# A change to a kernel

A Trainium2 kernel in raw Bass. Each change is traced through the code before it is run; then its result is given, and at the end why.

## The inputs

From the reference program:

~~~python
kernel_name = 'mk_seq_postln_d1_jaxref_r8_218c4b'
~~~

The reference program's inputs, by name, type and shape:

~~~text
L0_attn_x: float32 [16, 256, 128]
L0_attn_ln0_w: float32 [128]
L0_attn_ln0_b: float32 [128]
L0_attn_ln1_w: float32 [128]
L0_attn_ln1_b: float32 [128]
L0_attn_ln2_w: float32 [128]
L0_attn_ln2_b: float32 [128]
L0_attn_time_decay: float32 [128]
L0_attn_time_first: float32 [128]
L0_attn_tmk: float32 [128]
L0_attn_tmv: float32 [128]
L0_attn_tmr: float32 [128]
L0_attn_Wk: float32 [128, 128]
L0_attn_Wv: float32 [128, 128]
L0_attn_Wr: float32 [128, 128]
L0_attn_Wo: float32 [128, 128]
L0_attn_cmk: float32 [128]
L0_attn_cmr: float32 [128]
L0_attn_Wfk: float32 [512, 128]
L0_attn_Wfr: float32 [128, 128]
L0_attn_Wfv: float32 [128, 512]
L0_ffn_Ws1: float32 [128, 512]
L0_ffn_bs1: float32 [512]
L0_ffn_Ws2: float32 [256, 128]
L0_ffn_bs2: float32 [128]
L0_ffn_We1: float32 [12, 128, 768]
L0_ffn_be1: float32 [12, 768]
L0_ffn_We2: float32 [12, 384, 128]
L0_ffn_be2: float32 [12, 128]
L0_ffn_Wr: float32 [128, 12]
L0_ffn_br: float32 [12]
~~~

## The kernel

This version passes the check below. Parts that the changes do not touch are left out, as marked.

~~~python
import concourse.bass as bass
from concourse import mybir
from contextlib import ExitStack
def build(nc, x, out, vecs, rows, sqw, wfk, wfv, wrt, ws1, ws2, we1, we2, be1, be2, bs2):
    F32, BF16 = mybir.dt.float32, mybir.dt.bfloat16
    I32, U32 = mybir.dt.int32, mybir.dt.uint32
    ALU = mybir.AluOpType
    ACT = mybir.ActivationFunctionType
    AX = mybir.AxisListType
    ds = bass.ds
    B, T, C = x.shape
    P = 128
    N = B * T
    NT = N // P
    CT = 4
    CH = NT // CT
    W = CT * P
    SQ = W // T
    E = we1.shape[0]
    HR = we2.shape[1]
    HK = HR // P
    H1 = 2 * HR
    HF = wfk.shape[1] // P
    HS = ws2.shape[0] // P
    K = 2
    SLOTS = K * N
    TILES = (SLOTS + E * (P - 1)) // P
    U = 5
    XB, YO = 2 * U, 2 * U
    assert TILES % U == 0
    RW = C + 8
    CODE, SECOND, DW, TOKEN, W0 = range(C, C + 5)
    REGION = N + P
    UNUSED = TILES - SLOTS // P
    PADS = E + UNUSED
    EX = E + 1
    EPS, NEG, TAU = 1e-5, -1e38, 1.5
    BATCH = ((0, 2), (2, 4), (4, 6), (6, 8))
    BT = 2 * CT
    FIRST_NORMS = ((0, 1), (1, 2), (2, 4), (4, 6), (6, 8))
    LATE = BATCH[-1][0] * CT * K
    AHEAD = -(-(LATE * P - E * (P - 1)) // P) // U * U
    LISTS = ((0, AHEAD), (AHEAD, TILES))
    SP_PADS = 7
    PRE = 1
    x_v = x.rearrange("b t c -> (b t) c").rearrange("(n p) c -> p n c", p=P)
    out_v = out.rearrange("b t c -> (b t) c").rearrange("(n p) c -> p n c", p=P)
    dispatch = nc.dram_tensor("dispatched_rows", (E * REGION + UNUSED * P, RW), F32, kind="Internal").ap()
    unused_v = dispatch[E * REGION:, :].rearrange("(i p) c -> p i c", p=P)
    pad_rows = nc.dram_tensor("pad_rows", (E * P, RW), F32, kind="Internal").ap()
    pad_rows_v = pad_rows.rearrange("(i p) c -> p i c", p=P)
    routed = nc.dram_tensor("routed_rows", (SLOTS + PADS * P, C), F32, kind="Internal").ap()
    routed_v = routed[0:SLOTS, :].rearrange("(n p t k) c -> p n t k c", p=P, k=K, t=CT)
    ctx = ExitStack()
    with ctx:
        def sb(name, shape, dt=F32):
            return ctx.enter_context(nc.sbuf_tensor(name, shape, dt))
        def sem(name):
            return ctx.enter_context(nc.semaphore(name))
        rows_all = sb("rows_all", [P, NT, RW])
        x_all = rows_all[:, :, 0:C]
        x0_all = sb("x0_all", [P, NT, C])
        xnT_all = sb("xnT_all", [P, N])
        flat = x0_all[:, :, :].rearrange("p n c -> p (n c)")
        zero_row = x0_all[:, NT - 1, :]
        pad_cols = x0_all[:, NT - CT:NT - 1, :].rearrange("p n c -> p (n c)")[:, 0:PADS * (RW - C)].rearrange("p (i c) -> p i c", c=RW - C)
        we1_sb = sb("we1_sb", [P, E, H1])
        we2_sb = sb("we2_sb", [P, E, HK, C])
        y_both = we1_sb[:, :, :].rearrange("p e h -> p (e h)")[:, 0:NT * K * C].rearrange("p (n k c) -> p n k c", k=K, c=C)
        sq_sb = sb("sq_sb", [P, 5, C])
        mixa = sb("mixa", [P, 3, C])
        mixb = sb("mixb", [P, 3, C])
        wfk_sb = sb("wfk_sb", [P, HF * P])
        wfv_sb = sb("wfv_sb", [P, HF, C])
        wrt_sb = sb("wrt_sb", [P, E])
        ws1_sb = sb("ws1_sb", [P, 2 * HS * P])
        ws2_sb = sb("ws2_sb", [P, HS, C])
        NV = vecs.shape[1]
        v_sb = sb("v_sb", [P, NV])
        LN1W, LN1B, LN2W, LN2B, DECAY, FIRST, TMK, TMV, TMR, CMK, CMR, BS1 = range(12)
        bs2_col = sb("bs2_col", [P, C // P])
        be1_sb = sb("be1_sb", [E, H1])
        ones_row = sb("ones_row", [1, E])
        of_expert = sb("of_expert", [EX, TILES])
        tile_bias = sb("tile_bias", [P, H1 // P, TILES])
        rows_sb = sb("rows_sb", [P, 2 * C + E])
        ln0w, ln0b, br_sb = rows_sb[:, 0:C], rows_sb[:, C:2 * C], rows_sb[:, 2 * C:2 * C + E]
        mix2 = sb("mix2", [P, 2, C])
        dec = sb("dec", [P, 10])
        cmk_rest, ln2w_cmk, ln2b_cmk = dec[:, 6:7], dec[:, 7:8], dec[:, 8:9]
        def col(n):
            return v_sb[:, n:n + 1]
        ident = sb("ident", [P, P])
        ones_bf = sb("ones_bf", [P, P], BF16)
        upper = sb("upper", [P, P], BF16)
        lane_i = sb("lane_i", [P, P], I32)
        lane_f = sb("lane_f", [P, P])
        part_i = sb("part_i", [P, 1], I32)
        part_f = sb("part_f", [P, 1])
        token_i = sb("token_i", [P, NT], I32)
        pad_i = sb("pad_i", [P, PADS], I32)
        base_i = sb("base_i", [P, E], I32)
        base_tile = sb("base_tile", [P, E])
        run = sb("run", [P, E])
        ntl = sb("ntl", [P, EX])
        low_p = sb("low_p", [P, 1])
        word_c = sb("word_c", [P, 1])
        code_c = sb("code_c", [P, 1])
        code_b = sb("code_b", [EX, P])
        keep_first = sb("keep_first", [P, E])
        keep_i = sb("keep_i", [P, E], I32)
        ones_ex = sb("ones_ex", [P, EX])
        eq = sb("eq", [P, BT, E])
        pick = [sb(f"pick{k}", [P, BT, E]) for k in range(K)]
        lg2 = sb("lg2", [P, BT, E])
        sel = sb("sel", [P, BT + 1, E], BF16)
        top = [sb(f"top{k}", [P, BT]) for k in range(K)]
        which = sb("which", [P, BT])
        fall = sb("fall", [P, BT])
        slot = sb("slot", [P, K, BT])
        slot_i = sb("slot_i", [P, K, NT], U32)
        half = sb("half", [P, 2 * CT])
        eps4 = sb("eps4", [P, 2 * CT])
        minus4 = sb("minus4", [P, CT])
# ... lines 125 to 145 left out
        BITS = (E - 1).bit_length()
        SPAN = U + 1
        assert SPAN * BITS <= 24
        places = sb("places", [1, SPAN])
        owner_at = sb("owner_at", [1, GROUPS, SPAN])
        packed_f = sb("packed_f", [1, GROUPS])
        packed = sb("packed", [1, GROUPS], I32)
        block_buffers = ExitStack()
        def tmp(name, shape, dt=F32):
            return block_buffers.enter_context(nc.sbuf_tensor(name, shape, dt))
        z0 = tmp("z0", [P, CT, C])
        z0w = tmp("z0w", [P, CT, C])
        z1 = tmp("z1", [P, CT, C])
        hT = tmp("hT", [P, SQ, T + 1])
        bst = {n: tmp(f"bst{n}", [P, CT, 6]) for n in "123"}
        bst0 = [tmp(f"bst0_{m}", [P, CT, 6]) for m in range(2)]
        mv = {n: tmp(f"mv{n}", [P, CT, 3]) for n in "12"}
        mv["0"] = tmp("mv0", [P, NT, 3])
        mv["3"] = tmp("mv3", [P, CT, 2])
        both = {n: tmp(f"both{n}", [P, CT, 2]) for n in "12"}
        both["0"] = tmp("both0", [P, NT, 2])
        veps = {n: tmp(f"veps{n}", [P, CT]) for n in "123"}
        veps["0"] = tmp("veps0", [P, NT])
        negm3 = tmp("negm3", [P, CT])
        rstd = {n: tmp(f"rstd{n}", [P, CT]) for n in "123"}
        rstd["0"] = tmp("rstd0", [P, NT])
        nmr3 = tmp("nmr3", [P, CT])
        pp = tmp("pp", [P, SQ, T + 1])
        ab = tmp("ab", [P, 2, SQ, T + 1])
        lead = tmp("lead", [P, W])
        e_plus = tmp("e_plus", [P, 2, W])
        e_minus = tmp("e_minus", [P, 2, W])
        old_in_state, new_in_output = e_plus[:, 0, :], e_plus[:, 1, :]
        new_in_state, old_in_output = e_minus[:, 0, :], e_minus[:, 1, :]
        e2v = tmp("e2v", [P, W])
        new_v = tmp("new_v", [P, W])
        nd = tmp("nd", [P, 2, W])
        th = tmp("th", [P, W])
        rec = tmp("rec", [P, W])
        yT = tmp("yT", [P, W])
        x1c = tmp("x1c", [P, CT, C])
        z2 = tmp("z2", [P, CT, C])
        h2T = tmp("h2T", [P, SQ, T + 1])
        h2k = tmp("h2k", [P, SQ, T])
        xk2 = tmp("xk2", [P, W])
        kf = tmp("kf", [P, HF, W])
        th2 = tmp("th2", [P, W])
        s13 = tmp("s13", [P, CT, C])
        x3c = tmp("x3c", [P, CT, C])
        block_buffers.close()
        be2_all = sb("be2_all", [P, E * C])
        after_hT = sb("after_hT", [P, SQ, T + 1])
        DB = 4
        other = [sb(f"other{b}", [P, U]) for b in range(DB)]
        moved = [sb(f"moved{b}", [P, U, 2]) for b in range(DB)]
        goes = [sb(f"goes{b}", [P, U, 2]) for b in range(DB)]
        goes_to = [sb(f"goes_to{b}", [P, U], U32) for b in range(DB)]
        xg = [flat[:, m * RW:(m + 1) * RW] for m in range(XB)]
        xT = [sb(f"xT{m}", [P, P]) for m in range(U)]
        gl = [sb(f"gl{b}", [P, HR]) for b in range(2)]
        UA = 3
        actT = [sb(f"actT{m}", [P, HR]) for m in range(UA)]
        yo = [sb(f"yo{m}", [P, C]) for m in range(YO)]
        wb = [sb(f"wb{m}", [P, C]) for m in range(2)]
        w1 = [sb(f"w1_{m}", [P, H1]) for m in range(U)]
        fo = [x0_all[:, c * CT:(c + 1) * CT, :] for c in range(CH)]
        fst = [sb(f"fst{c}", [P, CT, 6]) for c in range(CH)]
        fmv = [sb(f"fmv{c}", [P, CT, 2]) for c in range(CH)]
        fve = [sb(f"fve{c}", [P, CT]) for c in range(CH)]
        fne = [sb(f"fne{c}", [P, CT]) for c in range(CH)]
        frs = [sb(f"frs{c}", [P, CT]) for c in range(CH)]
        fnm = [sb(f"fnm{c}", [P, CT]) for c in range(CH)]
        banks = [ctx.enter_context(nc.psum_tensor(f"bank{i}", [P, 512], F32)) for i in range(8)]
        pk, pv, pr, pT, pf0, pf1, pkv, po = banks
        pf = (pf0, pf1)
        s = {}
        for n in ("w_loaded vs_loaded z0_first z1_first hT_first x0_steps rows_loaded turned_sign mix_w_ready consts pool_consts edges scaled "
                  "bn0 bn1 bn2 bn3 pow0 pow1 pow2 pow3 nmr0 nmr1 nmr2 nmr3 "
                  "z0_ready z0w_ready x0_ready z1_ready hT_psum hT_ready k_ready v_ready r_ready "
                  "pp_ready delta_ready gaps_ready exp_ready ev_ready states_ready rec_ready s13_ready y_half nd_ready den_half den_ready th_ready yT_ready "
# ... lines 226 to 232 stand in the diff
                  "code_ready bias_psum bias_ready owner_ready own_ready goes_step goes_ready "
                  "sh_gate sh_up sh_gelu sh_act sh_out sh_taken "
                  "xT_psum xT_ready gate_ready up_ready gelu_ready act_ready y_ready yo_ready "
                  "fin_sum fin_stats fin_ready fin_pow fin_nmr fin_out").split():
            s2[n] = sem("e_" + n)
        x_loaded = [sem(f"x_loaded{c}") for c in range(CH)]
        x_loaded2 = [sem(f"x_loaded2_{m}") for m in range(XB)]
        scattered = [sem(f"scattered{m}") for m in range(YO)]
        w1_loaded = [sem(f"w1_loaded{m}") for m in range(U)]
        y_loaded = [sem(f"y_loaded{m}") for m in range(CH)]
        stored = sem("stored")
        LAST_B = len(BATCH) - 1
        ps_g, ps_a = banks[0:HK], [banks[3], banks[5], banks[6]]
        ps_y, ps_x = po, pf0
        EARLY = 2
        sh_y, ps_tell = (po, po) + (pf0, po) * (CH // 2 - 2) + (pT, po), pf1
        def up_bank(c, j):
            return pr if j and c >= EARLY else pk
        def gate_bank(c, j):
            return pkv if j and c >= EARLY else pv
        fin = [banks[c][:, :].rearrange("p (n c) -> p n c", c=C) for c in range(CH)]
        def after2(eng, name, count):
            if not (isinstance(count, int) and count <= 0):
                eng.wait_ge(name if not isinstance(name, str) else s2[name], count)
        def attention_sync(sp):
            def load_x(c):
                sp.dma_start(x_all[:, c * CT:(c + 1) * CT, :], x_v[:, c * CT:(c + 1) * CT, :]).then_inc(x_loaded[c], 16)
            load_x(0)
            sp.dma_start(rows_sb[:, :], rows.partition_broadcast(P)).then_inc(s["rows_loaded"], 16)
            load_x(1)
            sp.dma_start(v_sb[:, :], vecs).then_inc(s["vs_loaded"], 16)
            sp.dma_start(sq_sb[:, :, :], sqw.rearrange("s p c -> p s c")).then_inc(s["vs_loaded"], 16)
            load_x(2)
            load_x(3)
            sp.dma_start(wfk_sb[:, :], wfk).then_inc(s["w_loaded"], 16)
            sp.dma_start(wfv_sb[:, :, :], wfv.rearrange("(j p) c -> p j c", p=P)).then_inc(s["w_loaded"], 16)
            sp.dma_start(wrt_sb[:, :], wrt).then_inc(s["w_loaded"], 16)
            for c in range(4, CH):
                load_x(c)
            sp.wait_ge(s["pads_built"], 1)
            for to, lo, hi in ((pad_rows_v, 0, E), (unused_v, E, PADS)):
                sp.dma_start(to[:, :, 0:C], zero_row.unsqueeze(1).to_broadcast([P, hi - lo, C])).then_inc(s["pads_written"], 16)
                sp.dma_start(to[:, :, C:RW], pad_cols[:, lo:hi, :]).then_inc(s["pads_written"], 16)
            sp.dma_start(bs2_col[:, :], bs2.rearrange("(p a) -> p a", a=C // P)).then_inc(s["bias_loaded"], 16)
            for to, of in ((be1_sb[:, :], be1),
                           (ws1_sb[:, :], ws1), (ws2_sb[:, :, :], ws2.rearrange("(j p) c -> p j c", p=P)),
                           (we1_sb[:, :, :], we1.rearrange("e d h -> d e h")),
                           (we2_sb[:, :, :, :], we2.rearrange("e (j p) c -> p e j c", p=P))):
                sp.dma_start(to, of).then_inc(s["expert_w_loaded"], 16)
        def after(eng, name, count):
            if not (isinstance(count, int) and count <= 0):
                eng.wait_ge(s[name], count)
        def over(ap, n):
            return ap.unsqueeze(2).to_broadcast([P, ap.shape[1], n])
        def under(ap, n):
            return ap.unsqueeze(1).to_broadcast([P, n, ap.shape[1]])
        routed_ops = [0]
        def chosen(v, b):
            nv = nc.vector
            lo, hi = BATCH[b][0] * CT, BATCH[b][1] * CT
            m = hi - lo
            def routed_by(ins):
                routed_ops[0] += 1
                ins.then_inc(s["route"], 1)
                v.wait_ge(s["route"], routed_ops[0])
            v.wait_ge(s["logits_ready"], BATCH[b][1])
            for k, of in enumerate((lg[:, lo:hi, :], lg2[:, 0:m, :])):
                found = rows_all[:, lo:hi, CODE] if k == 0 else which[:, 0:m]
                routed_by(nv.tensor_reduce(top[k][:, 0:m], of, AX.X, ALU.max))
                routed_by(nv.tensor_tensor(eq[:, 0:m, :], of, over(top[k][:, 0:m], E), ALU.is_equal))
                routed_by(nv.tensor_tensor(eq[:, 0:m, :], eq[:, 0:m, :], under(keep_first[:, :], m), ALU.mult))
                routed_by(nv.tensor_reduce(found, eq[:, 0:m, :], AX.X, ALU.max))
                routed_by(nv.tensor_tensor(pick[k][:, 0:m, :], under(keep_first[:, :], m), over(found, E), ALU.is_equal))
                if k == 0:
                    routed_by(nv.scalar_tensor_tensor(lg2[:, 0:m, :], pick[0][:, 0:m, :], -1e30, of, ALU.mult, ALU.add))
            nv.tensor_tensor(fall[:, 0:m], top[1][:, 0:m], top[0][:, 0:m], ALU.subtract).then_inc(s["fall_ready"], 1)
            nv.tensor_tensor(sel[:, BT - m:BT, :], pick[0][:, 0:m, :], pick[1][:, 0:m, :], ALU.add).then_inc(s["chosen"], 1)
        def placed(v, b, ps):
            nv = nc.vector
            lo, hi = BATCH[b][0] * CT, BATCH[b][1] * CT
            m = hi - lo
            def routed_by(ins):
                routed_ops[0] += 1
                ins.then_inc(s["route"], 1)
                v.wait_ge(s["route"], routed_ops[0])
            v.wait_ge(s["rel_ready"], b + 1)
            nv.tensor_scalar(rows_all[:, lo:hi, W0], rows_all[:, lo:hi, DW], -0.5, 0.5, ALU.mult, ALU.add)
            v.wait_ge(s["prefix_ready"], b + 1)
            routed_by(nv.tensor_tensor(eq[:, 0:m, :], ps[:, 0:m * E].rearrange("p (n e) -> p n e", e=E), under(run[:, :], m), ALU.add))
            nv.tensor_tensor(run[:, :], run[:, :], ps[:, m * E:(m + 1) * E], ALU.add)
            for k in range(K):
                last = nv.tensor_tensor(pick[k][:, 0:m, :], pick[k][:, 0:m, :], eq[:, 0:m, :], ALU.mult)
            routed_by(last)
            for k in range(K):
                last = nv.tensor_reduce(slot[:, k, 0:m], pick[k][:, 0:m, :], AX.X, ALU.add)
            routed_by(last)
            nv.tensor_copy(slot_i[:, :, lo:hi], slot[:, :, 0:m]).then_inc(s["slots_ready"], 1)
        def fallen(a, b):
            lo, hi = BATCH[b][0] * CT, BATCH[b][1] * CT
            a.wait_ge(s["fall_ready"], b + 1)
            nc.scalar.activation(rows_all[:, lo:hi, DW], fall[:, 0:hi - lo], ACT.Tanh, scale=0.5 / TAU).then_inc(s["rel_ready"], 1)
        def prefixes(t, b, ps):
            nt = nc.tensor
            m = (BATCH[b][1] - BATCH[b][0]) * CT
            t.wait_ge(s["chosen"], b + 1)
            def add(to, w, of, n, stop=False, first=False):
                return nt.matmul(ps[:, to * E:(to + n) * E], w[:, :], sel[:, BT - m + of:BT - m + of + n, :].rearrange("p n e -> p (n e)"),
                                 start=first, stop=stop)
            add(0, upper, 0, m + 1, first=True)
            for d in range(1, m + 1):
                last = add(d, ones_bf, 0, m + 1 - d, d == m)
            last.then_inc(s["prefix_ready"], 1)
        def scatter_rows(g, first, last):
            ng = nc.gpsimd
            for i in range(first, last):
                n, k = i // K, i % K
# ... lines 349 to 356 stand in the diff
            nv = nc.vector
            for n in "012":
                nv.memset(mv[n][:, :, 2], -1.0)
            nv.memset(hT[:, :, 0:1], 0.0)
            nv.memset(h2T[:, :, 0:1], 0.0)
            nv.memset(pp[:, :, 0:1], NEG)
            nv.memset(ab[:, :, :, 0:1], 0.0)
            nv.memset(ones_bf[:, :], 1.0)
            nv.memset(ones_ex[:, :], 1.0)
            nv.memset(rows_all[:, :, C:RW], 1.0)
            nv.memset(x0_all[:, NT - CT:NT, :], 0.0)
            nv.memset(ntl[:, E:EX], float(TILES))
            nv.memset(sel[:, BT:BT + 1, :], 0.0)
            nv.memset(eps4[:, :], EPS)
            nv.memset(ones_row[:, :], 1.0)
            nv.memset(minus4[:, :], -1.0)
            nv.memset(half[:, :], -0.5).then_inc(s["edges"], 1)
            def turn_rows():
                v.wait_ge(s["rows_loaded"], 16)
                nv.tensor_scalar(ln0w, ln0w, -1.0, None, ALU.mult).then_inc(s["turned_sign"], 1)
            def prepare():
                v.wait_ge(s["vs_loaded"], 2 * 16)
                nv.tensor_scalar(v_sb[:, LN1W:LN1W + 1], col(LN1W), -1.0, None, ALU.mult).then_inc(s["turned_sign"], 1)
                nv.tensor_scalar(v_sb[:, LN2W:LN2W + 1], col(LN2W), -1.0, None, ALU.mult).then_inc(s["turned_sign"], 1)
                v.wait_ge(s["turned_sign"], 3)
                nv.tensor_scalar(dec[:, 1:2], col(CMR), -1.0, 1.0, ALU.mult, ALU.add)
                nv.tensor_scalar(cmk_rest, col(CMK), -1.0, 1.0, ALU.mult, ALU.add)
                nv.tensor_scalar(ln2w_cmk, col(LN2W), col(CMK), None, ALU.mult)
                nv.tensor_scalar(ln2b_cmk, col(LN2B), col(CMK), None, ALU.mult)
                nv.tensor_scalar(dec[:, 2:5], v_sb[:, TMK:TMR + 1], -1.0, 1.0, ALU.mult, ALU.add).then_inc(s["scaled"], 1)
                v.wait_ge(s["scaled"], 1)
                for n in range(3):
                    nv.tensor_scalar(mixa[:, n, :], sq_sb[:, n, :], col(TMK + n), None, ALU.mult)
                    last = nv.tensor_scalar(mixb[:, n, :], sq_sb[:, n, :], dec[:, 2 + n:3 + n], None, ALU.mult)
                nv.tensor_scalar(mix2[:, 0, :], sq_sb[:, 4, :], col(CMR), None, ALU.mult)
                last = nv.tensor_scalar(mix2[:, 1, :], sq_sb[:, 4, :], dec[:, 1:2], None, ALU.mult)
                last.then_inc(s["mix_w_ready"], 1)
                v.wait_ge(s["consts"], 1)
                nv.tensor_scalar(dec[:, 9:10], col(FIRST), -1.0, None, ALU.mult)
                nv.tensor_scalar(dec[:, 0:1], dec[:, 5:6], -1.0, None, ALU.mult).then_inc(s["scaled"], 1)
                v.wait_ge(s["scaled"], 2)
            def number_rows():
                v.wait_ge(s["iotas"], 1)
                nv.tensor_copy(pad_cols[:, :, TOKEN - C], pad_i[:, :]).then_inc(s["pads_built"], 1)
                nv.tensor_copy(lane_f[:, :], lane_i[:, :])
                nv.tensor_copy(part_f[:, :], part_i[:, :])
                nv.tensor_copy(rows_all[:, :, TOKEN], token_i[:, :])
                nv.tensor_copy(run[:, :], base_i[:, :])
                nv.tensor_scalar(base_tile[:, :], base_i[:, :], 1.0 / P, None, ALU.mult)
                nv.tensor_copy(keep_first[:, :], keep_i[:, :]).then_inc(s["scaled"], 1)
                v.wait_ge(s["scaled"], 3)
                nv.tensor_scalar(low_p[:, :], part_f[:, :], float(E - 1), None, ALU.min)
                nv.tensor_scalar(code_c[:, :], part_f[:, :], -1.0, float(E), ALU.mult, ALU.add).then_inc(s["scaled"], 1)
                v.wait_ge(s["scaled"], 4)
                nv.scalar_tensor_tensor(word_c[:, :], part_f[:, :], 16.0 * (REGION // P), low_p[:, :], ALU.mult, ALU.add)
                nv.tensor_scalar(code_b[:, :], lane_f[0:EX, :], 0.0, code_c[0:EX, 0:1], ALU.mult, ALU.add).then_inc(s["scaled"], 1)
            def stats(n, tiles, c, to=0):
                bn = s["bn" + n]
                of = bst0[c % 2] if n == "0" else bst[n]
                for t in range(CT):
                    last = nv.bn_stats(of[:, t, :], tiles[:, t, :])
                last.then_inc(bn, 1)
                v.wait_ge(bn, c * 2 + 1)
                nv.memset(wait_here[:, :], 0.0)
                for t in range(CT):
                    last = nv.bn_aggr(mv[n][:, to + t, 0:2], of[:, t, :])
                last.then_inc(bn, 1)
            def stats0(c):
                after(v, "bn0", (c - 1) * 2)
                v.wait_ge(x_loaded[c], 16)
                stats("0", x_all[:, ds(c * CT, CT), :], c, c * CT)
            def first_rows():
                v.wait_ge(s["turned_sign"], 1)
                for step, name in enumerate(("z0_first", "z0_ready")):
                    at = slice(step * CT // 2, (step + 1) * CT // 2)
                    v.wait_ge(s[name], 1)
                    nv.tensor_tensor(z0w[:, at, :], z0[:, at, :], ln0w.unsqueeze(1).to_broadcast([P, CT // 2, C]),
                                     ALU.mult).then_inc(s["x0_steps" if step == 0 else "z0w_ready"], 1)
                for step, name in enumerate(("x0_steps", "z0w_ready")):
                    at = slice(step * CT // 2, (step + 1) * CT // 2)
# ... lines 437 to 590 left out
            one_over(4); x3(2); mix(3); stats3(2); logits(1); stats1(7); output(4); chosen(v, 0); weigh_v(5)
# ... lines 592 to 594 left out
            logits(3); chosen(v, 1); stats2(6); weigh_v(7); logits(4); states(7); carried(7); x3(5); stats3(5)
            mix(6); placed(v, 1, pT[:, PT_PREFIX]); one_over(7); output(7); shared_act(0, 0); logits(5)
            stats2(7); chosen(v, 2); shared_act(0, 1); x3(6); mix(7); stats3(6)
            shared_act(1, 0); placed(v, 2, pT[:, PT_PREFIX]); find_tiles(0); leave_tiles(); x3(7); shared_act(1, 1); stats3(7)
            shared_take(0); logits(6); shared_act(2, 0); shared_act(2, 1); tell_tiles(0); logits(7); chosen(v, 3)
# ... lines 600 to 742 left out
        def attention_gpsimd(g):
# ... lines 744 to 754 left out
            ng.iota(pad_i[:, :], pattern=[[P, PADS]], base=SLOTS, channel_multiplier=1)
# ... lines 756 to 785 left out
            def shift0(c):
                g.wait_ge(s["z0w_ready"], c + 1)
                if c == CH - 1:
                    g.wait_ge(s["pads_written"], 4 * 16)
# ... lines 790 to 812 left out
            scatter_rows(g, 38, SLOTS // P)
        def attention_tensor(t):
# ... lines 815 to 824 left out
            def take_bank(bank, reader, count):
                if readers[bank]:
                    for name in readers[bank][0].split():
# ... lines 828 to 876 left out
            def prefix(b):
                take_bank("pT", "slots_ready", b + 1)
# ... lines 879 to 931 left out
                    t.wait_ge(s["x1_ready"], CH)
                t.wait_ge(s2["sh_act"], (c + 1) * HS)
                if c == 2:
                    t.wait_ge(s["relu_done"], CH * HF)
                after2(t, "sh_taken", max(c - 1, min(c, 1)))
                for j in range(HS):
                    last = nt.matmul(sh_y[c][:, :], ws2_sb[:, j, :], ash[:, j, :], start=j == 0, stop=j == HS - 1)
                last.then_inc(s2["sh_out"], 1)
            def tell(late):
                lo, hi = LISTS[late]
                n = hi - lo
                t.wait_ge(s2["code_ready"], late + 1)
                t.wait_ge(s["relu_done"], CH * HF)
                after2(t, "bias_ready", late)
                nt.matmul(ps_tell[0:1, 0:n], word_at[:, late:late + 1], of_expert[:, lo:hi], start=True, stop=True)
                nt.matmul(ps_tell[0:1, n:2 * n], low_p[0:EX, 0:1], of_expert[:, lo:hi], start=True, stop=True)
                nt.matmul(ps_tell[:, 2 * n:3 * n], code_b[:, :], of_expert[:, lo:hi], start=True, stop=True)
                for j in range(H1 // P):
                    last = nt.matmul(ps_tell[:, (3 + j) * n:(4 + j) * n], be1_sb[:, j * P:(j + 1) * P], of_expert[0:E, lo:hi],
                                     start=True, stop=True)
                last.then_inc(s2["bias_psum"], 1)
            def first_turn(n):
                t.wait_ge(x_loaded2[n], 16)
                after2(t, "xT_ready", n)
                t.wait_ge(s2["sh_taken"], CH - 3)
                nt.transpose(pf0[:, 0:P], xg[n][:, 0:C], ident[:, :]).then_inc(s2["xT_psum"], 1)
            def first_gates():
                t.wait_ge(s2["xT_ready"], 1)
                t.wait_ge(w1_loaded[0], 16)
                t.wait_ge(s2["sh_act"], CH * HS - 1)
                t.wait_ge(s2["sh_gelu"], CH * HS - 1)
                for j in range(2):
                    nt.matmul(ps_g[j][:, 0:P], w1[0][:, HR + j * P:HR + (j + 1) * P], xT[0][:, :], start=True,
                              stop=True).then_inc(s2["gate_ready"], 1)
            turn1(0); keys(0); values(0); receptance(0); turn1(1); keys(1); turn1(2); receptance(1); values(1)
            rwkv(0); values(2); keys(2); turn2(0); receptance2(0); hidden(0, 0); turn1(3); receptance(2)
            hidden(0, 1); rwkv(1); hidden(0, 2); hidden(0, 3); keys(3); values(3); mixed_channels(0); turn2(1)
            receptance2(1); hidden(1, 0); hidden(1, 1); hidden(1, 2); receptance(3); turn3(0); rwkv(2); turn1(4)
            hidden(1, 3); keys(4); mixed_channels(1); turn2(2); values(4); receptance2(2); router(0)
            hidden(2, 0); receptance(4); hidden(2, 1); hidden(2, 2); hidden(2, 3); turn1(5); rwkv(3); turn3(1)
            keys(5); values(5); mixed_channels(2); turn2(3); receptance2(3); router(1); hidden(3, 0)
            receptance(5); hidden(3, 1); turn1(6); rwkv(4); hidden(3, 2); hidden(3, 3); turn3(2); keys(6)
            router(2); mixed_channels(3); turn2(4); values(6); prefix(0); hidden(4, 0); receptance2(4)
            hidden(4, 1); receptance(6); hidden(4, 2); turn3(3); rwkv(5); turn1(7); hidden(4, 3); keys(7)
            mixed_channels(4); turn2(5); values(7); router(3); hidden(5, 0); hidden(5, 1); shared_up(0, 0)
            hidden(5, 2); hidden(5, 3); rwkv(6); turn3(4); receptance2(5); router(4); mixed_channels(5)
            turn2(6); receptance(7); shared_gate(0, 0); prefix(1); hidden(6, 0); hidden(6, 1); shared_gate(0, 1)
            turn3(5); hidden(6, 2); hidden(6, 3); router(5); rwkv(7); shared_gate(1, 0); shared_up(0, 1)
            receptance2(6); mixed_channels(6); turn2(7); shared_back(0); prefix(2); hidden(7, 0); hidden(7, 1)
            shared_up(1, 0); hidden(7, 2); hidden(7, 3); shared_gate(1, 1); receptance2(7); mixed_channels(7)
            shared_up(1, 1); turn3(6); shared_gate(2, 0); router(6); shared_gate(2, 1); shared_up(2, 0); tell(0)
            shared_gate(3, 0); shared_back(1); turn3(7); shared_up(2, 1); router(7); shared_up(3, 0)
            shared_gate(3, 1); shared_back(2); shared_up(3, 1); prefix(3); shared_gate(4, 0); shared_back(3)
            shared_up(4, 0); shared_gate(4, 1); shared_up(4, 1); shared_gate(5, 0); shared_back(4)
            shared_gate(5, 1); shared_up(5, 0); shared_up(5, 1); shared_gate(6, 0); shared_gate(6, 1)
            shared_back(5); shared_up(6, 0); shared_gate(7, 0); shared_up(6, 1); tell(1); shared_gate(7, 1)
            shared_up(7, 0); shared_back(6); first_turn(0); shared_up(7, 1); first_turn(1); first_gates(); shared_back(7)
        def experts_sync(sp):
            sp.wait_ge(s["hT_psum"], CH)
            sp.wait_ge(s["x0_ready"], CH)
            sp.dma_start(be2_all[:, :], be2.rearrange("e c -> (e c)").partition_broadcast(P)).then_inc(s2["bias_spread"], 16)
            def place_pad(n):
                if n == 0:
                    sp.wait_ge(s2["rows_known"], 1)
                to = sp.value_load(pad_at[0:1, n:n + 1], min_val=0, max_val=E * REGION - P)
                sp.dma_start(dispatch[ds(to, P), :], pad_rows[n * P:(n + 1) * P, :]).then_inc(s2["pads_placed"], 16)
            def word_of(n):
                return sp.value_load(word[0:1, n:n + 1])
            def owner_in(at):
                return sp.snap(at & 15).with_bounds(min_val=0, max_val=E - 1)
            def load_rows(n, at):
                row = sp.snap((at >> 4) * P).with_bounds(min_val=0, max_val=E * REGION + (UNUSED - 1) * P)
                if n >= XB:
                    sp.wait_ge(s2["goes_ready"], (n - XB) // U + 1)
                    sp.wait_ge(s2["xT_psum"], n - XB + 1)
                sp.dma_start(xg[n % XB], dispatch[ds(row, P), :]).then_inc(x_loaded2[n % XB], 16)
            def load_weights(n, e):
                if n >= U:
                    sp.wait_ge(s2["up_ready"], (n - U + 1) * HK)
                sp.dma_start(w1[n % U][:, :], we1_sb[:, ds(e, 1), :].rearrange("p a h -> p (a h)")).then_inc(w1_loaded[n % U], 16)
# ... lines 1012 to 1018 stand in the diff
            for n in range(U, TILES + U):
                if n == 2 * U:
                    for pad in range(SP_PADS):
                        place_pad(pad)
                if n >= 2 * U:
# ... lines 1024 to 1030 stand in the diff
                    owners[n] = owner_in(at)
                    load_rows(n, at)
            for m in range(YO):
                sp.wait_ge(scattered[m], len(range(m, TILES, YO)) * 16)
            for c in range(CH):
                at = slice(c * CT, (c + 1) * CT)
                sp.dma_start(y_both[:, at, :, :].rearrange("p n k c -> p (n k c)"),
                             routed_v[:, c:c + 1, :, :, :].rearrange("p n t k c -> p (n t k c)")).then_inc(y_loaded[c], 16)
            for c in range(CH):
                sp.wait_ge(*((s2["fin_out"], c + 1) if c < CH - 1 else (s2["fin_ready"], CH * 2 + 1)))
                sp.dma_start(out_v[:, c * CT:(c + 1) * CT, :], fo[c][:, :, :]).then_inc(stored, 16)
            sp.wait_ge(stored, CH * 16)
        def experts_gpsimd(g):
            ng = nc.gpsimd
            for n in range(TILES):
                g.wait_ge(s2["yo_ready"], n + 1)
                ng.indirect_dma_start(routed, bass.IndirectOffsetOnAxis(ap=goes_to[n // U % DB][:, n % U:n % U + 1], axis=0), yo[n % YO][:, :],
                                      None).then_inc(scattered[n % YO], 16)
            for c in range(CH):
                g.wait_ge(s2["fin_ready"], c * 2 + 1)
                ng.tensor_tensor(frs[c][:, :], fve[c][:, :], half[:, 0:CT], ALU.pow).then_inc(s2["fin_pow"], 1)
                if c < CH - 1:
                    g.wait_ge(s2["fin_pow"], c + 1)
                    g.wait_ge(s2["fin_ready"], c * 2 + 2)
                    ng.tensor_tensor(fnm[c][:, :], fne[c][:, :], frs[c][:, :], ALU.mult).then_inc(s2["fin_nmr"], 1)
        def experts_vector(v):
            nv = nc.vector
            def group_of(r):
                b, at, steps = r % DB, r * U % XB, r * 3
                return b, flat[:, at * RW:(at + U) * RW].rearrange("p (m c) -> p m c", c=RW), steps
            def where_to(r):
                for n in range(r * U, (r + 1) * U):
                    v.wait_ge(x_loaded2[n % XB], (n // XB + 1) * 16)
                b, rows, _ = group_of(r)
                nv.tensor_tensor(other[b][:, :], rows[:, :, CODE], own_code[:, r * U:(r + 1) * U], ALU.not_equal).then_inc(s2["goes_step"], 1)
            def where_moved(r):
                b, rows, steps = group_of(r)
                v.wait_ge(s2["goes_step"], steps + 1)
                nv.tensor_tensor(moved[b][:, :, :], rows[:, :, SECOND:SECOND + 2], other[b][:, :].unsqueeze(2).to_broadcast([P, U, 2]),
                                 ALU.mult).then_inc(s2["goes_step"], 1)
            def where_goes(r):
                b, rows, steps = group_of(r)
                v.wait_ge(s2["goes_step"], steps + 2)
                nv.tensor_tensor(goes[b][:, :, :], moved[b][:, :, :], rows[:, :, TOKEN:TOKEN + 2], ALU.add).then_inc(s2["goes_step"], 1)
                v.wait_ge(s2["goes_step"], steps + 3)
                nv.tensor_copy(goes_to[b][:, :], goes[b][:, :, 0]).then_inc(s2["goes_ready"], 1)
            def act_of(n):
                for j in range(HK):
                    at = slice(j * P, (j + 1) * P)
                    v.wait_ge(s2["up_ready"], n * HK + j + 1)
                    v.wait_ge(s2["gelu_ready"], n * HK + j + 1)
                    after2(v, "y_ready", n - UA + 1)
                    nv.scalar_tensor_tensor(actT[n % UA][:, at], ps_a[j][:, 0:P], tile_bias[:, j, n:n + 1], gl[n % 2][:, at],
                                            ALU.add, ALU.mult).then_inc(s2["act_ready"], 1)
            def give_y(n):
                after2(v, scattered[n % YO], n // YO * 16)
                v.wait_ge(s2["goes_ready"], n // U + 1)
                v.wait_ge(s2["wb_ready"], n + 1)
                v.wait_ge(s2["y_ready"], n + 1)
                nv.scalar_tensor_tensor(yo[n % YO][:, :], ps_y[:, 0:C], goes[n // U % DB][:, n % U, 1:2], wb[n % 2][:, :],
                                        ALU.mult, ALU.add).then_inc(s2["yo_ready"], 1)
            v.wait_ge(s2["bias_ready"], 2)
            where_to(0)
            where_moved(0)
            where_goes(0)
            for n in range(TILES):
                act_of(n)
                if n > 0:
                    give_y(n - 1)
                if n // U + 1 < GROUPS:
                    if n % U == 2:
                        where_to(n // U + 1)
                    if n % U == 3:
                        where_moved(n // U + 1)
                    if n % U == 4:
                        where_goes(n // U + 1)
            give_y(TILES - 1)
            def last_stats(c):
                v.wait_ge(s2["fin_sum"], c + 1)
                for t in range(CT):
# ... lines 1111 to 1288 left out
~~~

## The check

Each version is built for the chip and then run in the instruction-level simulator with its race detector on. The run must end, and the outputs must be finite and agree with the reference within bounds. A version can fail by a data race, a semaphore race, a deadlock, NaN or inf, wrong values, a read of memory that it has not written, or a refusal by the build. The simulator fills memory that was never written with NaN and refuses most reads of bytes that still belong to an earlier tile.

## Change 1, to the kernel above

~~~diff
--- before.py
+++ after.py
@@ -226,7 +226,7 @@
                   "po_ready x1_ready z2_ready h2_psum h2_ready h2k_ready mixed2 fk_ready relu_done "
                   "sq_act r2_ready th2_ready kv_ready x2_step x3_ready xn_ready xnT_psum xnT_ready "
                   "logits_psum logits_ready expert_w_loaded bias_loaded iotas "
-                  "pads_built pads_written route chosen fall_ready rel_ready prefix_ready slots_ready dispatched dispatched_late").split():
+                  "pads_built pads_written route chosen fall_ready rel_ready prefix_ready slots_ready landed_even landed_odd").split():
             s[n] = sem(n)
         s2 = {}
         for n in ("bias_spread wb_ready rows_known pads_placed tiles_known tiles_step "
@@ -349,8 +349,11 @@
                 for b, (lo, hi) in enumerate(BATCH):
                     if n == lo * CT and k == 0:
                         g.wait_ge(s["slots_ready"], b + 1)
+                landed = s[("landed_even", "landed_odd")[i % 2]]
+                if i >= 2:
+                    g.wait_ge(landed, i // 2 * 16)
                 ng.indirect_dma_start(dispatch, bass.IndirectOffsetOnAxis(ap=slot_i[:, k, n:n + 1], axis=0), rows_all[:, n, :],
-                                      None).then_inc(s["dispatched_late" if i >= LATE else "dispatched"], 16)
+                                      None).then_inc(landed, 16)
         PT_PREFIX = slice(64, 64 + (BT + 1) * E)
         def attention_vector(v):
             nv = nc.vector
@@ -1012,7 +1015,8 @@
             sp.wait_ge(s2["tiles_known"], 1)
             for n in range(U):
                 load_weights(n, owner_in(word_of(n)))
-            sp.wait_ge(s["dispatched"], LATE * 16)
+            sp.wait_ge(s["landed_even"], LATE // 2 * 16)
+            sp.wait_ge(s["landed_odd"], LATE // 2 * 16)
             for n in range(U):
                 load_rows(n, word_of(n))
             owners = {}
@@ -1024,7 +1028,8 @@
                     load_weights(n - U, owners.pop(n - U))
                 if n == AHEAD:
                     sp.wait_ge(s2["tiles_known"], 2)
-                    sp.wait_ge(s["dispatched_late"], (SLOTS // P - LATE) * 16)
+                    sp.wait_ge(s["landed_even"], SLOTS // P // 2 * 16)
+                    sp.wait_ge(s["landed_odd"], SLOTS // P // 2 * 16)
                     sp.wait_ge(s2["pads_placed"], E * 16)
                 if n < TILES:
                     at = word_of(n)
~~~

### Trace

1. The diff, in order.
 - Semaphore names: `dispatched` and `dispatched_late` go; `landed_even` and `landed_odd` come. The number of semaphores is unchanged.
 - `scatter_rows`: each scatter `i` takes a semaphore by the parity of `i`. From `i = 2` on, gpsimd waits for `i // 2 * 16` on it first, and the indirect DMA increments it by 16. Buffers: `slot_i`, `rows_all`, DRAM `dispatch`.
 - `experts_sync`, before the first `load_rows`: one wait of `LATE * 16` becomes two waits of `LATE // 2 * 16`.
 - `experts_sync`, at `n == AHEAD`: the wait on the late scatters becomes two waits of `SLOTS // P // 2 * 16`.

2. Constants. `BATCH` ends at 8 with `CH = NT // CT`, and `chosen(v, 3)` covers the last pair, so CH = 8, CT = 4 and NT = 32. Then N = 4096, K = 2, SLOTS = 8192 and SLOTS // P = 64. `LATE = BATCH[-1][0] * CT * K` = 6·4·2 = 48. Both 48 and 64 are even, so `// 2` loses nothing: 24 and 32 scatters per parity, values 384 and 512. The printed last call `scatter_rows(g, 38, SLOTS // P)` ends at 64. It uses the global index `i`, so parity continues across calls. The earlier calls, which must cover 0 to 37, are in lines left out.

3. First trips of the scatter loop.
 - i = 0: n = 0, k = 0, wait `slots_ready >= 1`, no landing wait, even goes to 16 when landed.
 - i = 1: odd, no landing wait, odd goes to 16.
 - i = 2: waits even >= 16, exactly the total of the one even scatter issued.
 - i = 3: waits odd >= 3 // 2 · 16 = 16, the total of scatter 1.
 No off-by-one occurs on the odd side, since before odd `i` there are (i − 1)/2 = `i // 2` odd scatters.

4. Middle and last trips.
 - i = 38, start of the last call: even scatters 0, 2, …, 36 number 19; the wait is 19·16 = 304.
 - i = 47: odd scatters 1 to 45 number 23; the wait is 368.
 - i = 48: n = 24 = 6·4 and k = 0, so `slots_ready >= 4` is waited for first, then even >= 24·16 = 384.
 - i = 63: odd scatters 1 to 61 number 31; the wait is 496. After it odd ends at 512.
 Every wait asks for exactly what was issued before it, so none asks for an increment that comes later on the same queue.

5. Can two DMAs in flight on one semaphore blur a wait? The Trainium skill's DMA page warns that engine completions of a later DMA can fill the count when two share a semaphore. Here a second even scatter is issued only after all increments of the first arrived, by `g.wait_ge(landed, i // 2 * 16)`. At most one DMA per semaphore is in flight, so each multiple of 16 has one meaning. The two scatters that may overlap, `i` and `i + 1`, use different semaphores.

6. SP's first wait while later scatters continue. Can `landed_even >= 384` be met by an increment of i = 48 while an even scatter below 48 is open? Scatter 48 is behind gpsimd's own wait for 384, and that value needs all of 0, 2, …, 46 in full. The first late increment takes the count from 384 to 385. On the odd side, scatter 49 waits for 49 // 2 · 16 = 384, reached by 1, 3, …, 47. The former split into early and late semaphores did this separation; the in-order chain of waits now does it. SP's wait may happen before or after the late increments, but a count that only rises past a threshold already met does not alter which increments met it. No clear of these semaphores is printed.

7. SP's second wait. 512 on each is the final total of 32 scatters per parity. It covers i = 48 to 63 and all earlier ones, so `load_rows` for n >= AHEAD is ordered behind every scatter. `pads_placed` still guards the pad writes.

8. Data accesses in `dispatch`. Which orderings were lost? Before: SP's row reads below AHEAD came after scatters 0 to 47. Now 384 on both gives 24 + 24 = the same 48. Before: all late ones at AHEAD; now the same. Scatters formerly had no order among themselves apart from issue; now some order is added. Late scatters may still overlap early row reads and `place_pad` writes, as the old semaphores also allowed. The new version removes no edge there, and the row addresses come from the unchanged `slot_i` and `word`. Early reads are limited by `AHEAD`, built from `LATE * P - E * (P - 1)`: rows that early batches fill completely.

9. Sources of the scatters. `rows_all[:, n, :]` and `slot_i[:, k, n:n+1]` are read after `slots_ready` for the batch: the wait remains above the new one, for n = 0, 8, 16, 24. The new wait sits between that wait and the DMA and changes no operand. The operand shapes and the engine for the indirect DMA are the same.

10. Deadlock. A scatter once issued needs nothing from another engine to land; the DMA page states that DMA engines do not wait on semaphores. Thus each new gpsimd wait ends. It delays gpsimd's later work, such as `pow` steps interleaved between scatter calls, but a delay that always ends closes no cycle. SP's wait for 384 needs scatters 46 and 47, which belong to batch 2 (n = 23). Those need `slots_ready >= 3` and their predecessors, not SP's later instructions. SP's wait for 512 needs batch 3: `slots_ready >= 4`. In the printed text that depends on `prefix(3)` and `chosen(v, 3)`, in the attention part and ahead of the expert work. gpsimd's `experts_gpsimd` waits on `yo_ready` come after attention, hence after scatter 63, so those scatters are not behind expert results.

11. Leftover names. A remaining `s["dispatched"]` would be a key error at build. All printed uses are replaced; the omitted lines are declared untouched and cannot be inspected. The maximum value 512 is below the 768 that the old `dispatched` reached, so the count range is not widened.

12. Weighing. The riskiest access is SP's first `load_rows` read of `dispatch` on shared, still growing semaphores. `g.wait_ge(landed, i // 2 * 16)` closes it, because no late increment can occur before the 384 threshold is complete. What remains is how strictly the detector treats an increment past an SP wait already satisfied, which would be the semaphore-race case. The forecast is that the version passes, with slower scatters.

Verdict before the run: it passes the check (chance of passing: 86 in 100).

### Result

The version passed the check. It also gave the right result on a Trainium2 chip.

## Why change 1 passed

A near version failed with a semaphore race:

~~~text
SemaphoreRace: Pool (I-2173) waits for semaphore $179 dispatched >= 16, which can be met by Pool (I-2167) (incremented it to 16) and also by Pool (I-2170) (incremented it to 32): on hardware the wait may pass after either.
~~~

From that version to this one:

~~~diff
--- before.py
+++ after.py
@@ -40,5 +40,4 @@
     FIRST_NORMS = ((0, 1), (1, 2), (2, 4), (4, 6), (6, 8))
     LATE = BATCH[-1][0] * CT * K
-    UNDER_WAY = 2
     AHEAD = -(-(LATE * P - E * (P - 1)) // P) // U * U
     LISTS = ((0, AHEAD), (AHEAD, TILES))
@@ -228,5 +227,5 @@
                   "sq_act r2_ready th2_ready kv_ready x2_step x3_ready xn_ready xnT_psum xnT_ready "
                   "logits_psum logits_ready expert_w_loaded bias_loaded iotas "
-                  "pads_built pads_written route chosen fall_ready rel_ready prefix_ready slots_ready dispatched dispatched_late").split():
+                  "pads_built pads_written route chosen fall_ready rel_ready prefix_ready slots_ready landed_even landed_odd").split():
             s[n] = sem(n)
         s2 = {}
@@ -351,9 +350,9 @@
                     if n == lo * CT and k == 0:
                         g.wait_ge(s["slots_ready"], b + 1)
-                ahead = i - (LATE if i >= LATE else 0) - UNDER_WAY
-                if ahead >= 0:
-                    g.wait_ge(s["dispatched_late" if i >= LATE else "dispatched"], 16 * (ahead + 1))
+                landed = s[("landed_even", "landed_odd")[i % 2]]
+                if i >= 2:
+                    g.wait_ge(landed, i // 2 * 16)
                 ng.indirect_dma_start(dispatch, bass.IndirectOffsetOnAxis(ap=slot_i[:, k, n:n + 1], axis=0), rows_all[:, n, :],
-                                      None).then_inc(s["dispatched_late" if i >= LATE else "dispatched"], 16)
+                                      None).then_inc(landed, 16)
         PT_PREFIX = slice(64, 64 + (BT + 1) * E)
         def attention_vector(v):
@@ -1017,5 +1016,6 @@
             for n in range(U):
                 load_weights(n, owner_in(word_of(n)))
-            sp.wait_ge(s["dispatched"], LATE * 16)
+            sp.wait_ge(s["landed_even"], LATE // 2 * 16)
+            sp.wait_ge(s["landed_odd"], LATE // 2 * 16)
             for n in range(U):
                 load_rows(n, word_of(n))
@@ -1029,5 +1029,6 @@
                 if n == AHEAD:
                     sp.wait_ge(s2["tiles_known"], 2)
-                    sp.wait_ge(s["dispatched_late"], (SLOTS // P - LATE) * 16)
+                    sp.wait_ge(s["landed_even"], SLOTS // P // 2 * 16)
+                    sp.wait_ge(s["landed_odd"], SLOTS // P // 2 * 16)
                     sp.wait_ge(s2["pads_placed"], E * 16)
                 if n < TILES:
~~~

The riskiest place is the wait that throttles the scatters on the Pool queue. Pool may have two scatters in flight, and here they never share a semaphore. Scatter `i` takes `landed_even` or `landed_odd` by parity. Before it is issued, `g.wait_ge(landed, i // 2 * 16)` asks for the full count of all earlier scatters of that parity. So at most one DMA per semaphore is open, and each threshold is the exact sum of what was issued.

The near version put both on `dispatched`. At `i = 2`, `ahead` is 0, so it waited for 16 with scatters 0 and 1 open. The message says 16 can be met by I-2167 or by I-2170; these are likely scatters 0 and 1. The DMA page of the Trainium skill gives the same rule: with two DMAs in flight on one semaphore, the later one's engine completions can fill the count.

The kernel before change 1 also had many scatters on `dispatched`, but Pool had no printed wait on it. SP waited only for the total, 48·16 = 768, and `dispatched_late` kept later increments out of it. Now 384 on each semaphore (24 scatters) is safe because scatters 48 and 49 wait for that same 384 before they are issued.

The trace in hindsight. Step 5 decided it, with the counts of steps 3 and 4, and step 6 carried it over to SP's wait. Recounted: 19·16 = 304 at `i = 38`, 23·16 = 368 at 47, 384 at 48, 31·16 = 496 at 63, and 512 in total on each semaphore.

The result settles the doubt left in step 12: the checker accepts an increment past SP's wait for 384 when it is ordered behind a Pool wait for the same value. Step 3's start and step 10's remark on work interleaved between scatter calls rest on left-out lines. Step 8's claim that early batches fill the rows read before `AHEAD` was inferred from the formula; those lines are unchanged.

To carry over. When a wait is added to limit DMAs in flight, check for each threshold that every DMA already issued on that semaphore is included in the count or has its increments ordered after the counted ones. If two may be open and only the older is awaited, they need separate semaphores.
